# A change to a kernel

A Trainium2 kernel in raw Bass. Each change is traced through the code before it is run; then its result is given, and at the end why.

## The inputs

From the reference program:

~~~python
kernel_name = 'mk_xattn_ffn_d4_seqx_r8_31d0da'
~~~

The reference program's inputs, by name, type and shape:

~~~text
x: float32 [128, 64, 128]
ctx_768: float32 [128, 64, 96]
L0_xattn_Wq: float32 [128, 1024]
L0_xattn_Wk: float32 [96, 1024]
L0_xattn_Wv: float32 [96, 1024]
L0_xattn_Wo: float32 [1024, 128]
L0_xattn_bo: float32 [128]
L0_ffn_shared_w1: float32 [256, 128]
L0_ffn_shared_w2: float32 [128, 256]
L0_ffn_expert_w1: float32 [8, 256, 128]
L0_ffn_expert_w2: float32 [8, 128, 256]
L0_ffn_router_w: float32 [8, 128]
L0_ffn_ln_gamma: float32 [128]
L0_ffn_ln_beta: float32 [128]
L1_xattn_Wq: float32 [128, 128]
L1_xattn_bq: float32 [128]
L1_xattn_Wk: float32 [96, 128]
L1_xattn_bk: float32 [128]
L1_xattn_Wv: float32 [96, 128]
L1_xattn_bv: float32 [128]
L1_xattn_Wo: float32 [128, 128]
L1_xattn_bo: float32 [128]
L1_ffn_w1: float32 [128, 512]
L1_ffn_b1: float32 [512]
L1_ffn_w2: float32 [512, 128]
L1_ffn_b2: float32 [128]
L2_xattn_Wq: float32 [128, 1024]
L2_xattn_Wk: float32 [96, 1024]
L2_xattn_Wv: float32 [96, 1024]
L2_xattn_Wo: float32 [1024, 128]
L2_xattn_bo: float32 [128]
L2_ffn_m1: float32 [128, 64]
L2_ffn_m2: float32 [64, 8, 64]
L2_ffn_mb: float32 [8, 64]
L2_ffn_w1: float32 [128, 8, 64]
L2_ffn_w2: float32 [64, 8, 128]
L2_ffn_b2: float32 [128]
L3_xattn_w_q: float32 [128, 1024]
L3_xattn_w_k: float32 [96, 1024]
L3_xattn_w_v: float32 [96, 1024]
L3_xattn_w_out: float32 [1024, 128]
L3_xattn_b_out: float32 [128]
L3_ffn_gate_w: float32 [8, 128]
L3_ffn_experts_gate_up: float32 [8, 352, 128]
L3_ffn_experts_down: float32 [8, 128, 176]
L3_ffn_shared_gate_w: float32 [352, 128]
L3_ffn_shared_up_w: float32 [352, 128]
L3_ffn_shared_down_w: float32 [128, 352]
L3_ffn_shared_expert_gate_w: float32 [1, 128]
~~~

## The kernel

This version passes the check below. Parts that the changes do not touch are left out, as marked.

~~~python
from contextlib import ExitStack
import numpy as np
import concourse.bass as bass
from concourse import mybir
F32 = mybir.dt.float32
F32R = mybir.dt.float32r
ALU = mybir.AluOpType
ACT = mybir.ActivationFunctionType
AX = mybir.AxisListType
P = 128
D = 128
CTX = 96
SEQ = 64
NT = 64
G = 4
NG = NT // G
GT = G * P
EPS = 1e-5
class Core:
    def __init__(self, nc, ctx, dram):
        self.nc, self.dram = nc, dram
        def sb(name, shape, dt=F32):
            return ctx.enter_context(nc.sbuf_tensor(name, shape, dt))
        self.x = sb("x", [P, NT + G, D])
        self.stats = sb("stats", [P, NT + G, 2])
        self.rstd = sb("rstd", [P, NT + G])
        self.xh = sb("xh", [P, G, D])
        self.xT = [sb(f"xT{s}", [P, GT]) for s in range(2)]
        self.xT_hi = [sb(f"xT_hi{s}", [P, GT], F32R) for s in range(2)]
        self.xT_lo = [sb(f"xT_lo{s}", [P, GT], F32R) for s in range(2)]
        self.bn = sb("bn", [P, G, 6])
        self.group_stats = sb("group_stats", [P, G, 2])
        self.spacer = sb("spacer", [P, 1])
        self.ident = sb("ident", [P, P])
        self.var_eps = sb("var_eps", [P, NT])
        self.root = sb("root", [P, NT])
        self.newton = sb("newton", [P, NT])
        self.bank = [ctx.enter_context(nc.psum_tensor(f"bank{i}", [P, 512], F32)) for i in range(8)]
def phase(nc, stack):
    taken = []
    def give_back():
        nc.clear_and_free_semaphores(taken)
        nc.all_engine_barrier()
    stack.callback(give_back)
    def sb(name, shape, dt=F32):
        return stack.enter_context(nc.sbuf_tensor(name, shape, dt))
    def sem(name):
        taken.append(nc.alloc_semaphore(name))
        return taken[-1]
    return sb, sem
def normalise_group(nc, dve, c, j, xh_ready, xt_done):
    dve.wait_ge(xt_done, j)
    for t in range(G):
        last = nc.vector.tensor_scalar(c.xh[:, t, :], c.x[:, j * G + t, :], c.stats[:, j * G + t, 0:1],
                                       c.rstd[:, bass.ds(j * G + t, 1)], ALU.subtract, ALU.mult)
    last.then_inc(xh_ready, 1)
def transpose_group(nc, pe, c, bank, j, xh_ready, xt_done):
    pe.wait_ge(xh_ready, j + 1)
    for t in range(G):
        last = nc.tensor.transpose(bank[:, t * P:(t + 1) * P], c.xh[:, t, :], c.ident[:, :])
    last.then_inc(xt_done, 1)
def keep_transposed(nc, act, c, bank, j, slot, xt_done, xT_ready, affine=None):
    act.wait_ge(xt_done, j + 1)
    if affine is None:
        nc.scalar.activation(c.xT[slot][:, :], bank[:, :], ACT.Copy).then_inc(xT_ready, 1)
    else:
        nc.scalar.activation(c.xT[slot][:, :], bank[:, :], ACT.Identity, scale=affine[:, 0:1], bias=affine[:, 1:2])\
            .then_inc(xT_ready, 1)
def split_transposed(nc, dve, c, j, slot, xT_ready, xT_split):
    dve.wait_ge(xT_ready, j + 1)
    nc.vector.tensor_copy(c.xT_hi[slot][:, :], c.xT[slot][:, :]).then_inc(xT_split, 1)
    dve.wait_ge(xT_split, 2 * j + 1)
    nc.vector.tensor_tensor(c.xT_lo[slot][:, :], c.xT[slot][:, :], c.xT_hi[slot][:, :].bitcast(F32), ALU.subtract)\
        .then_inc(xT_split, 1)
def product(nc, out, w, x, **last_flags):
    (w_hi, w_lo), (x_hi, x_lo) = w, x
    nc.tensor.matmul(out, w_hi, x_hi, start=True, stop=False)
    if w_lo is not None:
        nc.tensor.matmul(out, w_lo, x_hi, start=False, stop=False)
    return nc.tensor.matmul(out, w_hi, x_lo, start=False, stop=True)
def sweep(engine, group):
    group(0, 0, True)
    with engine.Fori(0, NG // 2 - 1) as j:
        group(2 * j + 1, 1, False)
        group(2 * j + 2, 0, False)
    group(NG - 1, 1, False)
def take_stats(nc, dve, c, i, bn_done, stats_done):
    nc.vector.memset(c.spacer[:, :], 0.0)
    for t in range(G):
        last = nc.vector.bn_stats(c.bn[:, t, :], c.x[:, i * G + t, :])
    last.then_inc(bn_done, 1)
    dve.wait_ge(bn_done, i + 1)
    nc.vector.memset(c.spacer[:, :], 0.0)
    for t in range(G):
        last = nc.vector.bn_aggr(c.group_stats[:, t, :], c.bn[:, t, :])
    last.then_inc(stats_done, 1)
    dve.wait_ge(stats_done, i + 1)
    nc.vector.tensor_copy(c.stats[:, bass.ts(i, G), :], c.group_stats[:, :, :])
def load_stream(c):
    nc = c.nc
    with ExitStack() as st:
        _, sem = phase(nc, st)
        x_in = [sem(f"x_in{q}") for q in range(4)]
        ident_in, pad_set = sem("ident_in"), sem("pad_set")
        bn_done, stats_done = sem("ld_bn_done"), sem("ld_stats_done")
        with nc.Block() as block:
            @block.sync
            def _(sp):
                for q in range(4):
                    s = slice(q * NT // 4, (q + 1) * NT // 4)
                    sp.dma_start(c.x[:, s, :], c.dram["x"][:, s, :]).then_inc(x_in[q], 16)
                sp.dma_start(c.ident[:, :], c.dram["ident"]).then_inc(ident_in, 16)
                sp.wait_ge(ident_in, 16)
            @block.gpsimd
            def _(pool):
                nc.gpsimd.memset(c.x[:, NT:, :], 0.0)
                nc.gpsimd.memset(c.stats[:, NT:, :], 0.0)
                nc.gpsimd.memset(c.rstd[:, NT:], 1.0).then_inc(pad_set, 1)
                pool.wait_ge(pad_set, 1)
            @block.vector
            def _(dve):
                for q in range(4):
                    dve.wait_ge(x_in[q], 16)
                with dve.Fori(0, NG) as i:
                    take_stats(nc, dve, c, i, bn_done, stats_done)
def token_scales(c, tag, twice=False):
    nc = c.nc
    r = c.rstd[:, 0:NT]
    with ExitStack() as st:
        sb, sem = phase(nc, st)
        first = sb(f"first{tag}", [P, NT])
        sums_ready, root_ready, chain = sem(f"var_eps{tag}"), sem(f"root{tag}"), sem(f"chain{tag}")
        with nc.Block() as block:
            @block.scalar
            def _(act):
                for n in range(1 + twice):
                    act.wait_ge(sums_ready, n + 1)
                    nc.scalar.activation(c.root[:, :], c.var_eps[:, :], ACT.Sqrt).then_inc(root_ready, 1)
            @block.vector
            def _(dve):
                count = [0]
                def link(ins):
                    count[0] += 1
                    ins.then_inc(chain, 1)
                    dve.wait_ge(chain, count[0])
                for n in range(1 + twice):
                    if n == 0:
                        link(nc.vector.tensor_scalar(c.var_eps[:, :], c.stats[:, 0:NT, 1], EPS, None, ALU.add))
                    else:
                        link(nc.vector.tensor_copy(first[:, :], r))
                        link(nc.vector.tensor_tensor(c.newton[:, :], r, r, ALU.mult))
                        link(nc.vector.tensor_tensor(c.newton[:, :], c.newton[:, :], c.stats[:, 0:NT, 1], ALU.mult))
                        link(nc.vector.tensor_scalar(c.var_eps[:, :], c.newton[:, :], EPS, None, ALU.add))
                    dve.sem_inc(sums_ready, 1)
                    dve.wait_ge(root_ready, n + 1)
                    link(nc.vector.reciprocal(r, c.root[:, :]))
                    link(nc.vector.tensor_tensor(c.newton[:, :], r, r, ALU.mult))
                    link(nc.vector.tensor_tensor(c.newton[:, :], c.newton[:, :], c.var_eps[:, :], ALU.mult))
                    link(nc.vector.tensor_scalar(c.newton[:, :], c.newton[:, :], -0.5, 1.5, ALU.mult, ALU.add))
                    link(nc.vector.tensor_tensor(r, r, c.newton[:, :], ALU.mult))
                    if n == 1:
                        link(nc.vector.tensor_tensor(r, r, first[:, :], ALU.mult))
class Softmax:
    def __init__(self, c, tag, heads, sb, sem):
        self.c, self.KS = c, heads // 2
        self.values = sb(f"values{tag}", [P, 2, G, 2, D])
        self.prob = sb(f"prob{tag}", [P, 2, GT])
        self.diag = sb(f"diag{tag}", [P, 2, G, 2, P])
        self.neg_max = sb(f"neg_max{tag}", [P, 2, 8])
        self.total = sb(f"total{tag}", [P, 2, 8])
        self.inv = sb(f"inv{tag}", [P, 2, 8])
        self.s_bank, self.pt_bank, self.o_bank = c.bank[2:4], c.bank[4], c.bank[7]
        self.zeroed, self.S_done, self.PT_done, self.O_done, self.dA_kept, self.dB_kept = (
            sem(n) for n in ("zeroed", "S_done", "PT_done", "O_done", "dA_kept", "dB_kept"))
        self.max_ready, self.exp_done, self.inv_ready, self.prob_ready, self.out_read = (
            sem(n) for n in ("max_ready", "exp_done", "inv_ready", "prob_ready", "out_read"))
    def start(self, pe):
        pe.sem_inc(self.S_done, 2)
        pe.sem_inc(self.O_done, 2)
        for free_at_first in (self.dA_kept, self.dB_kept, self.out_read):
            pe.sem_inc(free_at_first, 1)
    def scores(self, pe, i, k, queries, keys):
        for b in range(8):
            for h in range(2):
                last = self.c.nc.tensor.matmul(self.s_bank[k % 2][h * SEQ:(h + 1) * SEQ, b * SEQ:(b + 1) * SEQ],
                                               queries[:, h, b * SEQ:(b + 1) * SEQ],
                                               keys[:, b * SEQ:(b + 1) * SEQ], start=True, stop=True)
        last.then_inc(self.S_done, 1)
    def transposed_probs(self, pe, i, k):
        n = i * self.KS + k
        pe.wait_ge(self.prob_ready, n + 1)
        pe.wait_ge(self.dA_kept, n + 1)
        pe.wait_ge(self.dB_kept, n + 1)
        for t in range(G):
            last = self.c.nc.tensor.transpose(self.pt_bank[:, t * P:(t + 1) * P],
                                              self.prob[:, k % 2, t * P:(t + 1) * P], self.c.ident[:, :])
        last.then_inc(self.PT_done, 1)
    def output(self, pe, i, k):
        n = i * self.KS + k
        pe.wait_ge(self.dA_kept, n + 2)
        pe.wait_ge(self.dB_kept, n + 2)
        if k == 0:
            pe.wait_ge(self.out_read, i + 1)
        for t in range(G):
            for h in range(2):
                last = self.c.nc.tensor.matmul(self.o_bank[:, t * D:(t + 1) * D], self.diag[:, k % 2, t, h, :],
                                               self.values[:, k % 2, t, h, :], start=(k == 0 and t == 0 and h == 0),
                                               stop=(k == self.KS - 1 and t == G - 1 and h == 1),
                                               skip_group_check=True)
        last.then_inc(self.O_done, 1)
    def keep_diag_first(self, act, i, k):
        n = i * self.KS + k
        act.wait_ge(self.PT_done, n + 1)
        act.wait_ge(self.O_done, n + 1)
        self.c.nc.scalar.activation(self.diag[0:SEQ, k % 2, :, :, 0:SEQ],
                                    self.pt_bank[0:SEQ, :].rearrange("p (t h q) -> p t h q", t=G, h=2),
                                    ACT.Copy).then_inc(self.dA_kept, 1)
    def exponentials(self, act, i, k):
        act.wait_ge(self.max_ready, i * self.KS + k + 1)
        for b in range(8):
            last = self.c.nc.scalar.activation(self.prob[:, k % 2, b * SEQ:(b + 1) * SEQ],
                                               self.s_bank[k % 2][:, b * SEQ:(b + 1) * SEQ], ACT.Exp,
                                               bias=self.neg_max[:, k % 2, b:b + 1],
                                               accum_out=self.total[:, k % 2, b:b + 1])
        last.then_inc(self.exp_done, 1)
    def keep_diag_second(self, dve, i, k):
        n = i * self.KS + k
        dve.wait_ge(self.PT_done, n + 1)
        dve.wait_ge(self.O_done, n + 1)
        self.c.nc.vector.tensor_copy(self.diag[SEQ:P, k % 2, :, :, SEQ:P],
                                     self.pt_bank[SEQ:P, :].rearrange("p (t h q) -> p t h q", t=G, h=2))\
            .then_inc(self.dB_kept, 1)
    def maxima(self, dve, i, k):
        dve.wait_ge(self.S_done, i * self.KS + k + 3)
        self.c.nc.vector.tensor_reduce(self.neg_max[:, k % 2, :],
                                       self.s_bank[k % 2][:, :].rearrange("p (b q) -> p b q", b=8),
                                       axis=AX.X, op=ALU.max, negate=True).then_inc(self.max_ready, 1)
    def normalise(self, dve, i, k):
        n = i * self.KS + k
        nc = self.c.nc
        dve.wait_ge(self.exp_done, n + 1)
        nc.vector.reciprocal(self.inv[:, k % 2, :], self.total[:, k % 2, :]).then_inc(self.inv_ready, 1)
        dve.wait_ge(self.inv_ready, n + 1)
        probs = self.prob[:, k % 2, :].rearrange("p (b q) -> p b q", b=8)
        nc.vector.tensor_tensor(probs, probs, self.inv[:, k % 2, :].unsqueeze(2).to_broadcast([P, 8, SEQ]), ALU.mult)\
            .then_inc(self.prob_ready, 1)
def load_context(sp, c, ct, ct_in, users_done, per_group, extra):
    for j in range(2):
        sp.dma_start(ct[j][0:CTX, :], c.dram["ctxT"][:, j * GT:(j + 1) * GT]).then_inc(ct_in[j], 16)
    with sp.Fori(1, NG // 2) as m:
        for slot in range(2):
            j = 2 * m + slot
            sp.wait_ge(users_done, (j - 1) * per_group + extra)
# ... lines 254 to 260 stand in the diff
def wide_attention(c, tag, heads, dh, scale):
    nc, dram = c.nc, c.dram
    K, KS, RH = CTX, heads // 2, 4
    with ExitStack() as st:
        sb, sem0 = phase(nc, st)
        sem = lambda name: sem0(f"{name}_{tag}")
        wq, wk = sb(f"wq{tag}", [dh, heads, D]), sb(f"wk{tag}", [dh, heads, K])
        wv, wo = sb(f"wv{tag}", [dh, heads, K]), sb(f"wo{tag}", [dh, heads, D])
        A_hi, A_lo = (sb(f"A{n}{tag}", [P, heads, K], F32R) for n in ("_hi", "_lo"))
        M_hi, M_lo = (sb(f"M{n}{tag}", [K, heads, D], F32R) for n in ("_hi", "_lo"))
        bo = sb(f"bo{tag}", [P, D])
        ct = [sb(f"ct{s}{tag}", [K, GT]) for s in range(2)]
        ct_hi, ct_lo = ([sb(f"ct{n}{s}{tag}", [K, GT], F32R) for s in range(2)] for n in ("_hi", "_lo"))
        tT = sb(f"tT{tag}", [K, 2, 2, GT])
        m = Softmax(c, tag, heads, sb, sem)
        t_bank, v_bank = c.bank[0:2], c.bank[5:7]
        w_in, bo_in, ct_in, ct_split = sem("w_in"), sem("bo_in"), [sem("ct_in0"), sem("ct_in1")], sem("ct_split")
        folded, hi_kept, lo_kept = sem("folded"), sem("hi_kept"), sem("lo_kept")
        xh_ready, xt_done, xT_ready, xT_split = sem("xh_ready"), sem("xt_done"), sem("xT_ready"), sem("xT_split")
        T_done, V_done = sem("T_done"), sem("V_done")
        tA_kept, tB_kept, vA_kept, vB_kept = (sem(n) for n in ("tA_kept", "tB_kept", "vA_kept", "vB_kept"))
        x_done, bn_done, stats_done = (sem(n) for n in ("x_done", "bn_done", "stats_done"))
        rounds = heads // RH
        with nc.Block() as block:
            @block.sync
            def _(sp):
                for dst, name in ((wq, "wq"), (wk, "wk"), (wv, "wv"), (wo, "wo")):
                    sp.dma_start(dst[:, :, :], dram[tag + name]).then_inc(w_in, 16)
                sp.dma_start(bo[:, :], dram[f"{tag}bo"]).then_inc(bo_in, 16)
                load_context(sp, c, ct, ct_in, m.S_done, KS, 2)
            @block.gpsimd
            def _(pool):
                nc.gpsimd.memset(m.diag[:, :, :, :, :], 0.0).then_inc(m.zeroed, 1)
                pool.wait_ge(m.zeroed, 1)
                for j in range(2):
                    split_context(nc, pool, ct, ct_hi, ct_lo, j, j, 0, ct_in, ct_split)
                with pool.Fori(1, NG // 2) as turn:
                    for slot in range(2):
                        split_context(nc, pool, ct, ct_hi, ct_lo, 2 * turn + slot, slot, turn, ct_in, ct_split)
            @block.tensor
            def _(pe):
                m.start(pe)
                for free_at_first in (tA_kept, tB_kept, vA_kept, vB_kept):
                    pe.sem_inc(free_at_first, 1)
                pe.wait_ge(w_in, 64)
                for r in range(rounds):
                    for u in range(RH):
                        h = r * RH + u
                        nc.tensor.matmul(c.bank[2 * r][:, u * K:(u + 1) * K], wq[:, h, :], wk[:, h, :],
                                         start=True, stop=True)
                        last = nc.tensor.matmul(c.bank[2 * r + 1][0:K, u * D:(u + 1) * D], wv[:, h, :], wo[:, h, :],
                                                start=True, stop=True)
                    last.then_inc(folded, 1)
                pe.wait_ge(lo_kept, 2 * rounds)
                transpose_group(nc, pe, c, t_bank[0], 0, xh_ready, xt_done)
                pe.wait_ge(m.zeroed, 1)
                def output(i, k):
                    pe.wait_ge(vA_kept, i * KS + k + 2)
                    pe.wait_ge(vB_kept, i * KS + k + 2)
                    m.output(pe, i, k)
                def group(i, slot, first):
                    for k in range(KS):
                        n = i * KS + k
                        before = (i, k - 1) if k else (i - 1, KS - 1)
                        if k == 0:
                            pe.wait_ge(xT_split, 2 * i + 2)
                            pe.wait_ge(ct_split, 2 * i + 2)
                        if k == KS - 1:
                            pe.wait_ge(xT_ready, i + 2)
                        x_parts = c.xT_hi[slot][:, :], c.xT_lo[slot][:, :]
                        for h, t_kept in ((0, tA_kept), (1, tB_kept)):
                            pe.wait_ge(t_kept, n + 1)
                            product(nc, t_bank[h][0:K, :], (A_hi[:, 2 * k + h, :], A_lo[:, 2 * k + h, :]), x_parts)\
                                .then_inc(T_done, 1)
                        m_parts = (M[:, 2 * k:2 * k + 2, :].rearrange("p h d -> p (h d)") for M in (M_hi, M_lo))
                        m_parts = tuple(m_parts)
                        for half, v_kept in ((0, vA_kept), (1, vB_kept)):
                            pe.wait_ge(v_kept, n + 1)
                            for u in range(2):
                                t = 2 * half + u
                                last = product(nc, v_bank[half][:, u * 256:(u + 1) * 256],
                                               (ct_hi[slot][:, t * P:(t + 1) * P], ct_lo[slot][:, t * P:(t + 1) * P]),
                                               m_parts)
                            last.then_inc(V_done, 1)
                        if k or not first:
                            m.transposed_probs(pe, *before)
                        pe.wait_ge(tA_kept, n + 2)
                        pe.wait_ge(tB_kept, n + 2)
                        if k == KS - 2:
                            transpose_group(nc, pe, c, t_bank[0], i + 1, xh_ready, xt_done)
                        m.scores(pe, i, k, tT[:, k % 2, :, :], ct[slot][:, :])
                        if k or not first:
                            output(*before)
                sweep(pe, group)
                m.transposed_probs(pe, NG - 1, KS - 1)
                output(NG - 1, KS - 1)
            @block.scalar
            def _(act):
                for r in range(rounds):
                    act.wait_ge(folded, r + 1)
                    hs = slice(r * RH, (r + 1) * RH)
                    nc.scalar.activation(A_hi[:, hs, :], c.bank[2 * r][:, 0:RH * K].rearrange("p (h k) -> p h k", h=RH),
                                         ACT.Copy, scale=scale).then_inc(hi_kept, 1)
                    nc.scalar.activation(M_hi[:, hs, :], c.bank[2 * r + 1][0:K, :].rearrange("p (h d) -> p h d", h=RH),
                                         ACT.Copy).then_inc(hi_kept, 1)
                keep_transposed(nc, act, c, t_bank[0], 0, 0, xt_done, xT_ready)
                def group(i, slot, first):
                    for k in range(KS):
                        n = i * KS + k
                        act.wait_ge(T_done, 2 * n + 1)
                        act.wait_ge(m.S_done, n + 1)
                        nc.scalar.activation(tT[:, k % 2, 0, :], t_bank[0][0:K, :], ACT.Copy).then_inc(tA_kept, 1)
                        act.wait_ge(V_done, 2 * n + 1)
                        act.wait_ge(m.O_done, n + 1)
                        nc.scalar.activation(m.values[:, k % 2, 0:2, :, :].rearrange("p t h d -> p (t h d)"),
# ... lines 376 to 384 left out
            def _(dve):
                normalise_group(nc, dve, c, 0, xh_ready, xt_done)
                for r in range(rounds):
                    hs = slice(r * RH, (r + 1) * RH)
                    dve.wait_ge(hi_kept, 2 * r + 1)
                    nc.vector.scalar_tensor_tensor(out=A_lo[:, hs, :].rearrange("p h k -> p (h k)"),
                                                   in0=c.bank[2 * r][:, 0:RH * K], scalar=scale,
                                                   in1=A_hi[:, hs, :].bitcast(F32).rearrange("p h k -> p (h k)"),
                                                   op0=ALU.mult, op1=ALU.subtract).then_inc(lo_kept, 1)
# ... lines 394 to 404 left out
                def finish(i):
                    xg = c.x[:, bass.ts(i, G), :]
                    dve.wait_ge(m.out_read, i + 2)
                    nc.vector.tensor_tensor(xg, xg, bo[:, :].unsqueeze(1).to_broadcast([P, G, D]), ALU.add)\
# ... lines 409 to 411 left out
                def group(i, slot, first):
                    for k in range(KS):
                        n = i * KS + k
                        dve.wait_ge(T_done, 2 * n + 2)
                        dve.wait_ge(m.S_done, n + 1)
                        nc.vector.tensor_copy(tT[:, k % 2, 1, :], t_bank[1][0:K, :]).then_inc(tB_kept, 1)
                        dve.wait_ge(V_done, 2 * n + 2)
                        dve.wait_ge(m.O_done, n + 1)
                        nc.vector.tensor_copy(m.values[:, k % 2, 2:4, :, :].rearrange("p t h d -> p (t h d)"),
                                              v_bank[1][:, :]).then_inc(vB_kept, 1)
                        if k or not first:
                            m.keep_diag_second(dve, *((i, k - 1) if k else (i - 1, KS - 1)))
                        m.maxima(dve, i, k)
                        if k == 0 and not first:
                            add_output(i - 1)
                        if k == 1:
                            normalise_group(nc, dve, c, i + 1, xh_ready, xt_done)
                        if k == KS // 2 and not first:
                            finish(i - 1)
                        if k == KS - 2:
                            split_transposed(nc, dve, c, i + 1, 1 - slot, xT_ready, xT_split)
                        m.normalise(dve, i, k)
                sweep(dve, group)
                m.keep_diag_second(dve, NG - 1, KS - 1)
                add_output(NG - 1)
                finish(NG - 1)
def narrow_attention(c, tag, heads, dh, scale):
    nc, dram = c.nc, c.dram
    K, KS = CTX, heads // 2
    with ExitStack() as st:
        sb, sem0 = phase(nc, st)
        sem = lambda name: sem0(f"{name}_{tag}")
        wq, wk, wv, wo = sb("nwq", [D, P]), sb("nwk", [K, P]), sb("nwv", [K, P]), sb("nwo", [P, D])
        wq_hi, wq_lo = sb("nwq_hi", [D, P], F32R), sb("nwq_lo", [D, P], F32R)
        wk_hi, wk_lo = sb("nwk_hi", [K, P], F32R), sb("nwk_lo", [K, P], F32R)
        bq, bk = sb("nbq", [P, 1]), sb("nbk", [P, 1])
        bv, bo = sb("nbv", [P, P]), sb("nbo", [P, D])
        head_mask = sb("head_mask", [P, heads])
        ct = [sb(f"nct{s}", [K, GT]) for s in range(2)]
        ct_hi, ct_lo = ([sb(f"nct{n}{s}", [K, GT], F32R) for s in range(2)] for n in ("_hi", "_lo"))
        qT = [sb(f"qT{s}", [P, GT]) for s in range(2)]
        kT = [sb(f"kT{s}", [P, GT]) for s in range(2)]
        v = [sb(f"v{s}", [P, G, P]) for s in range(2)]
        qm = sb("qm", [P, 2, 2, GT])
        o, oT = sb("o", [P, GT]), sb("oT", [P, GT])
        m = Softmax(c, tag, heads, sb, sem)
        xt_bank, ot_bank, qv_bank, y_bank = c.bank[0], c.bank[1], c.bank[5], c.bank[6]
        w_in, ct_in, ct_split, w_split = sem("w_in"), [sem("ct_in0"), sem("ct_in1")], sem("ct_split"), sem("w_split")
        xh_ready, xt_done, xT_ready, xT_split = sem("xh_ready"), sem("xt_done"), sem("xT_ready"), sem("xT_split")
        Q_done, K_done, V_done, q_kept, k_kept, v_kept = (
            sem(n) for n in ("Q_done", "K_done", "V_done", "q_kept", "k_kept", "v_kept"))
        qm_ready, values_ready = sem("qm_ready"), sem("values_ready")
        OT_done, oT_kept, Y_done, sum_done = (
            sem(n) for n in ("OT_done", "oT_kept", "Y_done", "sum_done"))
        x_done, bn_done, stats_done = (sem(n) for n in ("x_done", "bn_done", "stats_done"))
        loads = ((wq, "wq"), (wk, "wk"), (wv, "wv"), (wo, "wo"), (bq, "bq"), (bk, "bk"), (bv, "bv"), (bo, "bo"),
                 (head_mask, "mask"))
        def groups(engine, group):
            group(0, 0, 0)
            with engine.Fori(0, NG // 2 - 1) as j:
                group(2 * j + 1, 1, j + 1)
                group(2 * j + 2, 0, j + 1)
            group(NG - 1, 1, None)
        def is_first(i):
            return isinstance(i, int) and i == 0
        with nc.Block() as block:
            @block.sync
            def _(sp):
                for dst, name in loads:
                    sp.dma_start(dst[:, :], dram[tag + name]).then_inc(w_in, 16)
                load_context(sp, c, ct, ct_in, V_done, 1, 0)
            @block.gpsimd
            def _(pool):
                nc.gpsimd.memset(m.diag[:, :, :, :, :], 0.0).then_inc(m.zeroed, 1)
                pool.wait_ge(m.zeroed, 1)
                nc.gpsimd.memset(m.values[:, :, :, :, :], 0.0).then_inc(m.zeroed, 1)
                pool.wait_ge(m.zeroed, 2)
                split_context(nc, pool, ct, ct_hi, ct_lo, 0, 0, 0, ct_in, ct_split)
                def group(i, slot, turn):
                    for k in range(KS):
                        n = i * KS + k
                        if k == 0:
                            pool.wait_ge(v_kept, i + 1)
# ... lines 495 to 504 stand in the diff
            @block.tensor
            def _(pe):
                m.start(pe)
                pe.sem_inc(sum_done, 1)
                transpose_group(nc, pe, c, xt_bank, 0, xh_ready, xt_done)
                pe.wait_ge(w_in, 16 * len(loads))
                pe.wait_ge(w_split, 4)
                pe.wait_ge(m.zeroed, 2)
                def projections_qk(j, slot):
                    pe.wait_ge(xT_split, 2 * j + 2)
                    pe.wait_ge(ct_split, 2 * j + 2)
                    if not is_first(j):
                        pe.wait_ge(v_kept, j)
                    product(nc, qv_bank[:, :], (wq_hi[:, :], wq_lo[:, :]), (c.xT_hi[slot][:, :], c.xT_lo[slot][:, :]))\
                        .then_inc(Q_done, 1)
                    product(nc, xt_bank[:, :], (wk_hi[:, :], wk_lo[:, :]), (ct_hi[slot][:, :], ct_lo[slot][:, :]))\
                        .then_inc(K_done, 1)
                def projection_v(j, slot):
                    pe.wait_ge(q_kept, j + 1)
                    for t in range(G):
                        last = nc.tensor.matmul(qv_bank[:, t * P:(t + 1) * P], ct[slot][:, t * P:(t + 1) * P], wv[:, :],
                                                start=True, stop=True)
                    last.then_inc(V_done, 1)
                def output(i, k):
                    pe.wait_ge(values_ready, 4 * (i * KS + k + 1))
                    m.output(pe, i, k)
                def transposed_out(i):
                    pe.wait_ge(m.out_read, i + 2)
                    for t in range(G):
                        last = nc.tensor.transpose(ot_bank[:, t * P:(t + 1) * P], o[:, t * P:(t + 1) * P], c.ident[:, :])
                    last.then_inc(OT_done, 1)
                def projection_out(i):
                    pe.wait_ge(oT_kept, i + 1)
                    pe.wait_ge(sum_done, i + 1)
                    for t in range(G):
                        last = nc.tensor.matmul(y_bank[:, t * D:(t + 1) * D], oT[:, t * P:(t + 1) * P], wo[:, :],
                                                start=True, stop=True)
                    last.then_inc(Y_done, 1)
                def group(i, slot, turn):
                    first, more = is_first(i), turn is not None
                    for k in range(KS):
                        pe.wait_ge(qm_ready, 2 * (i * KS + k) + 2)
                        if k == 0:
                            pe.wait_ge(k_kept, i + 1)
                        m.scores(pe, i, k, qm[:, k % 2, :, :], kT[slot][:, :])
                        if k > 1 or not first:
                            output(*((i, k - 2) if k > 1 else (i - 1, KS + k - 2)))
                        if k or not first:
                            m.transposed_probs(pe, *((i, k - 1) if k else (i - 1, KS - 1)))
                        if k == 2 and not first:
                            transposed_out(i - 1)
                        if k == 3 and not first:
                            projection_out(i - 1)
                        if k == 3 and more:
                            transpose_group(nc, pe, c, xt_bank, i + 1, xh_ready, xt_done)
                        if k == 5 and more:
                            projections_qk(i + 1, 1 - slot)
                        if k == 6 and more:
                            projection_v(i + 1, 1 - slot)
                projections_qk(0, 0)
                projection_v(0, 0)
                groups(pe, group)
                output(NG - 1, KS - 2)
                m.transposed_probs(pe, NG - 1, KS - 1)
                output(NG - 1, KS - 1)
                transposed_out(NG - 1)
                projection_out(NG - 1)
            @block.scalar
            def _(act):
                keep_transposed(nc, act, c, xt_bank, 0, 0, xt_done, xT_ready)
                act.wait_ge(w_in, 16 * len(loads))
                def keep_qk(j, slot):
                    act.wait_ge(Q_done, j + 1)
# ... lines 578 to 586 left out
                def group(i, slot, turn):
                    first, more = is_first(i), turn is not None
# ... lines 589 to 606 left out
            def _(dve):
# ... lines 608 to 615 left out
                def keep_v(j, slot):
                    dve.wait_ge(V_done, j + 1)
                    nc.vector.tensor_tensor(v[slot][:, :, :], qv_bank[:, :].rearrange("p (t f) -> p t f", t=G),
                                            bv[:, :].unsqueeze(1).to_broadcast([P, G, P]), ALU.add).then_inc(v_kept, 1)
                def mask_queries(i, k, slot):
                    if k == 0:
                        dve.wait_ge(q_kept, i + 1)
                    for h in range(2):
                        nc.vector.tensor_scalar(qm[:, k % 2, h, :], qT[slot][:, :],
                                                head_mask[:, 2 * k + h:2 * k + h + 1], None, ALU.mult)\
# ... lines 626 to 631 left out
                def finish(i):
                    dve.wait_ge(sum_done, i + 2)
                    xg = c.x[:, bass.ts(i, G), :]
                    nc.vector.tensor_tensor(xg, xg, bo[:, :].unsqueeze(1).to_broadcast([P, G, D]), ALU.add)\
# ... lines 636 to 638 left out
                def group(i, slot, turn):
                    first, more = is_first(i), turn is not None
# ... lines 641 to 667 left out
        self.engine, self.sem, self.base, self.per, self.n = engine, sem, i * per, per, 0
# ... lines 669 to 674 left out
class Experts:
# ... lines 676 to 678 left out
    def run(self, load_weights, prepare_dve, prepare_pool, prepare_pe, prepare_act, route, weights, affine, row_scale):
# ... lines 680 to 685 left out
        sb, sem = self.sb, self.sem
        h = sb(f"h{tag}", [F, NH, GT])
        silu = sb(f"silu{tag}", [F, NB, GT]) if gated else None
# ... lines 689 to 702 left out
        with nc.Block() as block:
# ... lines 704 to 781 left out
            def _(dve):
# ... lines 783 to 785 left out
                def add(i, slot, ex):
# ... lines 787 to 790 left out
                    nc.vector.tensor_tensor(out, y_bank[ex % NY][:, :].rearrange("p (t d) -> p t d", t=G),
                                            self.gates[:, slot, :, ex:ex + 1].to_broadcast([P, G, D]), ALU.mult)\
# ... lines 793 to 800 left out
                def group(i, slot, first):
# ... lines 802 to 807 left out
                    nc.vector.tensor_tensor(shifted[:, :, :], logits[:, :, 0:8],
                                            self.top[:, :].unsqueeze(2).to_broadcast([P, G, 8]), ALU.subtract)\
                        .then_inc(shifted_ready, 1)
                    routing = route(nc, ch, e, slot)
                    for n in range(C):
# ... lines 813 to 818 left out
                        if gated:
                            dve.wait_ge(silu_done, i * C + n + 1)
                            nc.vector.tensor_tensor(h[:, n % NH, :], up_bank[n % NB][0:F, :], silu[:, n % NB, :],
                                                    ALU.mult).then_inc(h_ready, 1)
# ... lines 823 to 836 left out
def first_of_largest(nc, ch, values, order, largest, eq, key_max):
    def bc(a):
        return a[:, :].unsqueeze(2).to_broadcast([P, G, 8])
    return [
        lambda: ch.link(nc.vector.reduce_max(largest[:, :], values[:, :, 0:8], AX.X)),
        lambda: ch.link(nc.vector.tensor_tensor(eq[:, :, :], values[:, :, 0:8], bc(largest), ALU.is_equal)),
        lambda: ch.link(nc.vector.tensor_tensor(eq[:, :, :], eq[:, :, :],
                                                order[:, :].unsqueeze(1).to_broadcast([P, G, 8]), ALU.mult)),
# ... lines 845 to 847 left out
def softmax8(nc, ch, e, probs, total):
    return [
        lambda: ch.link(nc.vector.reduce_sum(total[:, :], e[:, :, 0:8], AX.X)),
        lambda: ch.link(nc.vector.reciprocal(total[:, :], total[:, :])),
        lambda: ch.link(nc.vector.tensor_tensor(probs[:, :, :], e[:, :, 0:8],
                                                total[:, :].unsqueeze(2).to_broadcast([P, G, 8]), ALU.mult)),
    ]
def ternary_moe(c):
# ... lines 856 to 858 left out
    with ExitStack() as st:
        x.sb, sem0 = phase(nc, st)
        x.sem = sem = lambda name: sem0(f"{name}_M0")
        sb = x.sb
# ... lines 863 to 879 left out
        def prepare_dve(dve):
# ... lines 881 to 885 left out
            for m, rows in ((0, 2 * E), (1, E)):
# ... lines 887 to 891 left out
                def bc(a):
                    return a.unsqueeze(2).to_broadcast([P, rows, width])
                link(nc.vector.tensor_reduce(s, W, axis=AX.X, op=ALU.add, apply_absolute_value=True))
                link(nc.vector.tensor_scalar(s, s, 1.0 / width, 1e-5, ALU.mult, ALU.max))
# ... lines 896 to 898 left out
                link(nc.vector.tensor_tensor(Q, W, bc(r), ALU.mult))
# ... lines 900 to 905 left out
                link(nc.vector.tensor_tensor(Q, Q, bc(s), ALU.mult))
# ... lines 907 to 927 left out
        def route(nc, ch, e, slot):
            return softmax8(nc, ch, e, probs, total) + first_of_largest(nc, ch, probs, order, largest, eq, key_max) + [
                lambda: ch.link(nc.vector.tensor_tensor(x.gates[:, slot, :, 1:9], eq[:, :, :],
                                                        largest[:, :].unsqueeze(2).to_broadcast([P, G, 8]), ALU.mult)),
# ... lines 932 to 934 left out
def gated_moe(c):
# ... lines 936 to 938 left out
    with ExitStack() as st:
        x.sb, sem0 = phase(nc, st)
        x.sem = sem = lambda name: sem0(f"{name}_M3")
        sb = x.sb
# ... lines 943 to 957 left out
        def route(nc, ch, e, slot):
# ... lines 959 to 962 left out
            ] + softmax8(nc, ch, e, probs, total) + first_of_largest(
                nc, ch, probs, order, largest, eq, key_max) + [
                lambda: ch.link(nc.vector.scalar_tensor_tensor(out=rest[:, :, :], in0=eq[:, :, :], scalar=-2.0,
                                                               in1=probs[:, :, :], op0=ALU.mult, op1=ALU.add)),
            ] + first_of_largest(nc, ch, rest, order, largest, eq2, key_max) + [
                lambda: ch.link(nc.vector.tensor_tensor(eq[:, :, :], eq[:, :, :], eq2[:, :, :], ALU.add)),
                lambda: ch.link(nc.vector.tensor_tensor(x.gates[:, slot, :, 2:10], eq[:, :, :], probs[:, :, :],
                                                        ALU.mult)),
# ... lines 971 to 984 left out
def piecewise_ffn(c):
    nc, dram = c.nc, c.dram
    with ExitStack() as st:
        sb, sem0 = phase(nc, st)
# ... lines 989 to 991 left out
        u, X, G0, G1 = (sb(n, [P, 4 * GT]) for n in ("pu", "pX", "pG0", "pG1"))
        y = sb("py", [P, G, D])
# ... lines 994 to 1000 left out
        with nc.Block() as block:
# ... lines 1002 to 1013 left out
            def _(pe):
# ... lines 1015 to 1017 left out
                with pe.Fori(0, NG) as i:
# ... lines 1019 to 1024 left out
                    for t in range(G):
                        for n in range(4):
                            last = nc.tensor.matmul(o_bank[0][:, t * D:(t + 1) * D],
                                                    u[:, n * GT + t * P:n * GT + (t + 1) * P], w2[:, n, :],
# ... lines 1029 to 1041 left out
            def _(dve):
                normalise_group(nc, dve, c, 0, xh_ready, xt_done)
                dve.wait_ge(w_in, 64)
                with dve.Fori(0, NG) as i:
                    ch = Chain(dve, chain, i, 6)
                    for n in range(4):
# ... lines 1048 to 1050 left out
                        last = nc.vector.tensor_scalar(u[:, n * GT:(n + 1) * GT], h_bank[n][:, :], b1[:, n:n + 1], GRID,
# ... lines 1052 to 1061 left out
                    ch.link(nc.vector.scalar_tensor_tensor(out=u[:, :], in0=u[:, :], scalar=GRID, in1=G1[:, :],
                                                           op0=ALU.add, op1=ALU.mult))
                    ch.link(nc.vector.scalar_tensor_tensor(out=u[:, :], in0=u[:, :], scalar=4.0, in1=G0[:, :],
                                                           op0=ALU.mult, op1=ALU.add))
                    nc.vector.tensor_scalar(u[:, :], u[:, :], GRID, GRID, ALU.add, ALU.subtract).then_inc(h_ready, 1)
                    dve.wait_ge(Y_done, i + 2)
                    ch.link(nc.vector.tensor_tensor(y[:, :, :], o_bank[0][:, :].rearrange("p (t d) -> p t d", t=G),
                                                    b2[:, :].unsqueeze(1).to_broadcast([P, G, D]), ALU.add))
# ... lines 1070 to 1074 left out
def masked_ffn(c):
    nc, dram = c.nc, c.dram
    with ExitStack() as st:
        sb, sem0 = phase(nc, st)
# ... lines 1079 to 1082 left out
        lr = sb("lr", [65, GT])
# ... lines 1084 to 1098 left out
        with nc.Block() as block:
# ... lines 1100 to 1104 left out
            def _(pool):
                nc.gpsimd.memset(lr[64:65, :], 1.0).then_inc(ones_set, 1)
                pool.wait_ge(w_in, 16 * len(loads))
                with pool.Fori(0, NG) as i:
                    for t in range(G):
                        pool.wait_ge(eq_ready, i * G + t + 1)
                        nc.gpsimd.tensor_tensor(eq[:, t % 2, :, :], eq[:, t % 2, :, :],
                                                order[:, :].unsqueeze(1).to_broadcast([P, 8, 64]), ALU.mult)\
# ... lines 1113 to 1166 left out
            def _(dve):
                normalise_group(nc, dve, c, 0, xh_ready, xt_done)
                dve.wait_ge(w_in, 16 * len(loads))
                with dve.Fori(0, NG) as i:
                    ch = Chain(dve, chain, i, 2 * G + 1)
                    for t in range(G):
# ... lines 1173 to 1177 left out
                        nc.vector.tensor_tensor(eq[:, s, :, :], logits,
                                                largest[:, s, :].unsqueeze(2).to_broadcast([P, 8, 64]), ALU.is_equal)\
# ... lines 1180 to 1182 left out
                        ch.link(nc.vector.tensor_tensor(eq[:, s, :, :], eq[:, s, :, :],
                                                        key_max[:, s, :].unsqueeze(2).to_broadcast([P, 8, 64]),
                                                        ALU.is_equal))
                        nc.vector.scalar_tensor_tensor(out=chosen[:, s, :], in0=mid_bank[s][:, :], scalar=0.0,
                                                       in1=eq[:, s, :, :].rearrange("p j y -> p (j y)"), op0=ALU.max,
                                                       op1=ALU.mult).then_inc(chosen_ready, 1)
# ... lines 1189 to 1195 left out
                    ch.link(nc.vector.tensor_tensor(xg, xg, b2[:, :].unsqueeze(1).to_broadcast([P, G, D]), ALU.add))
# ... lines 1197 to 1210 left out
ATTENTIONS = {
    "L0": dict(heads=8, dh=128, scale=128.0 ** -0.5),
    "L1": dict(heads=16, dh=8, scale=8.0 ** -0.5),
    "L2": dict(heads=16, dh=64, scale=64.0 ** -0.5),
    "L3": dict(heads=16, dh=64, scale=64.0 ** -0.5),
}
FFNS = {"L0": ternary_moe, "L1": piecewise_ffn, "L2": masked_ffn, "L3": gated_moe}
def build(nc, dram, only=None):
# ... lines 1219 to 1229 left out
def lay_out(inp):
    a = {k: np.asarray(v) for k, v in inp.items()}
    o = {
        "x": a["x"].reshape(NT, P, D).transpose(1, 0, 2),
        "ctxT": a["ctx_768"].reshape(NT * P, CTX).T,
# ... lines 1235 to 1237 left out
    for layer, cfg in ATTENTIONS.items():
        wq, wk, wv, wo, bo = (a[f"{layer}_xattn_{n}"] for n in names[layer].split())
        h, dh = cfg["heads"], cfg["dh"]
        o[f"{layer}bo"] = np.broadcast_to(bo, (P, D))
        if layer == "L1":
# ... lines 1243 to 1245 left out
            o["L1mask"] = np.repeat(np.eye(h, dtype=np.float32) * np.float32(cfg["scale"]), dh, axis=0)
            continue
        o[f"{layer}wq"] = wq.reshape(-1, h, dh).transpose(2, 1, 0)
        o[f"{layer}wk"] = wk.reshape(-1, h, dh).transpose(2, 1, 0)
        o[f"{layer}wv"] = wv.reshape(-1, h, dh).transpose(2, 1, 0)
        o[f"{layer}wo"] = wo.reshape(h, dh, D).transpose(1, 0, 2)
# ... lines 1252 to 1286 left out
~~~

## The check

Each version is built for the chip and then run in the instruction-level simulator with its race detector on. The run must end, and the outputs must be finite and agree with the reference within bounds. A version can fail by a data race, a semaphore race, a deadlock, NaN or inf, wrong values, a read of memory that it has not written, or a refusal by the build. The simulator fills memory that was never written with NaN and refuses most reads of bytes that still belong to an earlier tile.

## Change 1, to the kernel above

~~~diff
--- before.py
+++ after.py
@@ -254,7 +254,7 @@
             sp.dma_start(ct[slot][0:CTX, :], c.dram["ctxT"][:, bass.ts(j, GT)]).then_inc(ct_in[slot], 16)
 def split_context(nc, pool, ct, ct_hi, ct_lo, j, slot, turn, ct_in, ct_split):
     pool.wait_ge(ct_in[slot], 16 * (turn + 1))
-    nc.gpsimd.tensor_copy(ct_hi[slot][:, :], ct[slot][:, :]).then_inc(ct_split, 1)
+    nc.gpsimd.tensor_tensor(ct_hi[slot][:, :], ct[slot][:, :], ct[slot][:, :], ALU.max).then_inc(ct_split, 1)
     pool.wait_ge(ct_split, 2 * j + 1)
     nc.gpsimd.tensor_tensor(ct_lo[slot][:, :], ct[slot][:, :], ct_hi[slot][:, :].bitcast(F32), ALU.subtract)\
         .then_inc(ct_split, 1)
@@ -495,10 +495,11 @@
                         pool.wait_ge(m.O_done, n + 1)
                         for h in range(2):
                             old, new = 2 * ((k - 2) % KS) + h, 2 * k + h
+                            v_head = v[slot][:, :, new * dh:(new + 1) * dh]
+                            nc.gpsimd.tensor_tensor(m.values[:, k % 2, :, h, new * dh:(new + 1) * dh], v_head, v_head,
+                                                    ALU.max).then_inc(values_ready, 1)
                             nc.gpsimd.memset(m.values[:, k % 2, :, h, old * dh:(old + 1) * dh], 0.0)\
                                 .then_inc(values_ready, 1)
-                            nc.gpsimd.tensor_copy(m.values[:, k % 2, :, h, new * dh:(new + 1) * dh],
-                                                  v[slot][:, :, new * dh:(new + 1) * dh]).then_inc(values_ready, 1)
                         if k == 1 and turn is not None:
                             split_context(nc, pool, ct, ct_hi, ct_lo, i + 1, 1 - slot, turn, ct_in, ct_split)
                 groups(pool, group)
~~~

### Trace

1. Hunk one, in `split_context`: the write of `ct_hi[slot]` changes from a one-input copy to a Pool `tensor_tensor` max of `ct[slot]` with itself, still raising `ct_split` by 1. Hunk two, in the Pool `group` of `narrow_attention`: the copy of a `v` head into `m.values` becomes a max of `v_head` with itself and moves ahead of the memset of the old columns. Both still raise `values_ready` by 1.

2. Values of hunk one. max(a, a) is a for finite data, so the fp32 result equals what the copy carried. The output is F32R in both forms. Could the new form leave `ct_hi` in another format? The unchanged next instruction, `tensor_tensor(ct_lo[slot]..., ALU.subtract)`, is already a Pool `tensor_tensor` from fp32 inputs to an F32R output. Should hi be rounded slightly differently, lo is computed from the stored bits through `ct_hi[slot].bitcast(F32)`, so it takes up the remainder.

3. Operand legality of hunk one. Both inputs are SBUF, [96, 512] fp32, starting on the same partition as the output; no PSUM is involved. The Trainium skill's GPSIMD reference lists add, mul and max together as elementwise work that Pool can do but does slower than VectorE, which supports max as an op there. The two reads share a port pair with VectorE; that is a blocking lock, which costs time, not order.

4. Counts of hunk one. For j = 0 the max raises `ct_split` to 1, `pool.wait_ge(ct_split, 2 * j + 1)` waits for 1, and the subtract makes 2. PE waits for `2 * j + 2`, which is 2. For j = 7 the max makes 15, the wait is 15, the subtract makes 16 and PE wants 16. `pool.wait_ge(ct_in[slot], 16 * (turn + 1))` still precedes the first read of `ct`, and the second operand reads those same bytes. No new reader exists.

5. Shapes of hunk two. L1 has heads 16 and dh 8, so KS = 8. `v[slot]` is [P, 4, 128], so `v_head` is [P, 4, 8]. `m.values[:, k % 2, :, h, new*dh:(new+1)*dh]` is also [P, 4, 8]. `dh` is a parameter, and `slot` and `new` are bound before `v_head` is. Both sides are fp32 in SBUF on 128 partitions.

6. Does the swap let the memset erase fresh data? At k = 0, h = 0: old = 2*(6) = 12, new = 0; columns 96:104 are cleared and 0:8 written. At k = 1, h = 1: old = 15, new = 3. At k = 2, h = 0: old = 0, new = 4. At k = 7, h = 1: old = 11, new = 15. Since k-2 mod 8 never equals k, old and new are always distinct blocks, and the h index separates the other pair. The four writes of a turn are pairwise disjoint, so their order has no effect and no Pool core reads another's output. Each `values` slot ends the turn with only the current head nonzero.

7. Could PE see a half-finished slot? `pe.wait_ge(values_ready, 4 * (i * KS + k + 1))` asks for 4 at n = 0, 8 at n = 1 and 512 at n = 127. Each turn gives two increments for each of two heads, 4 in total, so every total matches. No printed wait uses an intermediate count that might have relied on memset coming first. The increments all come from Pool's one queue, as before.

8. Reuse of slots. `pool.wait_ge(m.O_done, n + 1)` stands before the h loop. PE starts `O_done` at 2, so at n = 2 the wait of 3 requires output 0 to be finished, which read values slot 0. The copy moving earlier stays after that wait. At n = 126 the wait of 127 requires output 124. The initial zeroing is closed by `pool.wait_ge(m.zeroed, 2)`.

9. Reads of `v`. At k = 0 `pool.wait_ge(v_kept, i + 1)` precedes the reads. The overwrite of `v[slot]` by `keep_v(i + 2)` needs `V_done`, whose matmul is issued at k = 6 of group i+1, after `output(i+1, 4)` has waited for 4*((i+1)*8+5) increments. That count is past every read made in group i, wherever each stands in its pair.

10. Nothing is removed with a wait attached, no buffer grows, and no semaphore total changes. Lines 589 to 606 and 641 to 667 are unseen, but the touched semaphores' printed users agree. The riskiest new access is the copy into `values` ahead of the memset, closed by the `O_done` wait and by `old` never equalling `new`. The remaining doubt is builder acceptance of max on Pool with an F32R output. The forecast is a pass.

Verdict before the run: it passes the check (chance of passing: 91 in 100).

### Result

The version was refused by the build.

~~~text
AssertionError: tensor_tensor on nc.gpsimd: max with in0 dt.float32, in1 dt.float32 and out dt.float32r has no Pool-engine datapath: with a floating-point out the Pool engine runs only pow, or add, subtract and mult on floating-point inputs (neuron-cc: NCC_IBIR766 "the Pool engine only supports pow/add/subtract/mult for float TensorTensor", or NCC_IXCG966 / NCC_IXCG083 when in0 is a 32- or 64-bit integer); use nc.vector.tensor_tensor
  line 1226, in build: (narrow_attention if layer == "L1" else wide_attention)(c, layer, **ATTENTIONS[layer])
  line 291, in wide_attention: @block.gpsimd
  line 296, in _: split_context(nc, pool, ct, ct_hi, ct_lo, j, j, 0, ct_in, ct_split)
  line 257, in split_context: nc.gpsimd.tensor_tensor(ct_hi[slot][:, :], ct[slot][:, :], ct[slot][:, :], ALU.max).then_inc(ct_split, 1)
~~~

## Why change 1 failed

Another version passed the same check. Against the failing version (the hunks that bear on the fault; 3 others are left out):

~~~diff
--- before.py
+++ after.py
@@ -115,6 +115,7 @@
             def _(pool):
                 nc.gpsimd.memset(c.x[:, NT:, :], 0.0)
                 nc.gpsimd.memset(c.stats[:, NT:, :], 0.0)
+                nc.gpsimd.memset(c.one[:, :], 1.0)
                 nc.gpsimd.memset(c.rstd[:, NT:], 1.0).then_inc(pad_set, 1)
                 pool.wait_ge(pad_set, 1)
             @block.vector
@@ -252,9 +253,10 @@
             j = 2 * m + slot
             sp.wait_ge(users_done, (j - 1) * per_group + extra)
             sp.dma_start(ct[slot][0:CTX, :], c.dram["ctxT"][:, bass.ts(j, GT)]).then_inc(ct_in[slot], 16)
-def split_context(nc, pool, ct, ct_hi, ct_lo, j, slot, turn, ct_in, ct_split):
+def split_context(nc, pool, c, ct, ct_hi, ct_lo, j, slot, turn, ct_in, ct_split):
     pool.wait_ge(ct_in[slot], 16 * (turn + 1))
-    nc.gpsimd.tensor_tensor(ct_hi[slot][:, :], ct[slot][:, :], ct[slot][:, :], ALU.max).then_inc(ct_split, 1)
+    nc.gpsimd.tensor_tensor(ct_hi[slot][:, :], ct[slot][:, :], c.one[0:CTX, :].to_broadcast([CTX, GT]), ALU.mult)\
+        .then_inc(ct_split, 1)
     pool.wait_ge(ct_split, 2 * j + 1)
     nc.gpsimd.tensor_tensor(ct_lo[slot][:, :], ct[slot][:, :], ct_hi[slot][:, :].bitcast(F32), ALU.subtract)\
         .then_inc(ct_split, 1)
@@ -496,12 +498,13 @@
                         for h in range(2):
                             old, new = 2 * ((k - 2) % KS) + h, 2 * k + h
                             v_head = v[slot][:, :, new * dh:(new + 1) * dh]
-                            nc.gpsimd.tensor_tensor(m.values[:, k % 2, :, h, new * dh:(new + 1) * dh], v_head, v_head,
-                                                    ALU.max).then_inc(values_ready, 1)
+                            nc.gpsimd.tensor_tensor(m.values[:, k % 2, :, h, new * dh:(new + 1) * dh], v_head, one,
+                                                    ALU.mult).then_inc(values_ready, 1)
                             nc.gpsimd.memset(m.values[:, k % 2, :, h, old * dh:(old + 1) * dh], 0.0)\
                                 .then_inc(values_ready, 1)
                         if k == 1 and turn is not None:
-                            split_context(nc, pool, ct, ct_hi, ct_lo, i + 1, 1 - slot, turn, ct_in, ct_split)
+                            split_context(nc, pool, c, ct, ct_hi, ct_lo, i + 1, 1 - slot, turn, ct_in, ct_split)
+                one = c.one[:, :].unsqueeze(2).to_broadcast([P, G, dh])
                 groups(pool, group)
             @block.tensor
             def _(pe):
~~~

The build refuses the first `split_context` call in `wide_attention`. Its line `nc.gpsimd.tensor_tensor(ct_hi[slot][:, :], ct[slot][:, :], ct[slot][:, :], ALU.max)` asks the Pool engine for a max with fp32 inputs and an F32R output. The message states the deciding rule: with a floating-point output, a Pool `tensor_tensor` runs only pow, or add, subtract and mult on floating-point inputs. No count, shape or order enters into it.

The second change, `v_head, v_head, ALU.max` into `m.values`, has fp32 operands throughout and breaks the same rule. The build stopped before reaching it, so its own refusal is not run; under the message's rule it is certain.

The passing version replaces both with `ALU.mult` by a column of ones. That op is on the permitted list, so the repair cures the fault. Multiplying by 1.0 keeps the finite value, apart from the output's F32R format. `nc.gpsimd.memset(c.one[:, :], 1.0)` supplies the operand in `load_stream`, ahead of the memset that raises `pad_set`.

In the kernel before the change both places used `tensor_copy`, which is not a `tensor_tensor` and so does not meet this rule. The neighbouring `ALU.subtract` is on the list.

On a chip. The build refuses this version, so no program exists and nothing reaches a chip.

The trace in hindsight. Step 3 went wrong. It held that the GPSIMD reference "lists add, mul and max together as elementwise work that Pool can do". That row only advises VectorE for "Elementwise add/mul/max on a tile" and puts GPSIMD under "Don't use"; it does not establish that a float max is legal there.

Step 2 leaned on the `ALU.subtract` neighbour, which shows that the F32R output is accepted with subtract and nothing about max. Step 5 checked shapes, dtype and memory of the second max but never its op.

Step 10 named "builder acceptance of max on Pool with an F32R output" as a doubt and still forecast a pass; the output being F32R was not the point, since any floating-point output is refused. Before the change, the printed code calls Pool `tensor_tensor` only with subtract and mult. That is a warning, while the rule itself comes from the message.

The recounts of `ct_split`, `values_ready`, `O_done` and the old and new columns hold.

To carry over. When a copy on `nc.gpsimd` becomes a `tensor_tensor`, check the ALU op against what Pool runs for that output dtype: for a floating-point output only pow, or add, subtract and mult on floating-point inputs. A page's advice about speed does not show that an op is legal.
